# A change to a kernel

A Trainium2 kernel in raw Bass. Each change is traced through the code before it is run; then its result is given, and at the end why.

## The inputs

The reference program's inputs, by name, type and shape:

~~~text
L0_attn_x: float32 [8, 512, 128]
L0_attn_Wq: float32 [128, 128]
L0_attn_bq: float32 [128]
L0_attn_Wk: float32 [128, 128]
L0_attn_bk: float32 [128]
L0_attn_Wv: float32 [128, 128]
L0_attn_bv: float32 [128]
L0_attn_gamma: float32 [128]
L0_attn_beta: float32 [128]
L0_ffn_ln_scale: float32 [128]
L0_ffn_ln_bias: float32 [128]
L0_ffn_attn_w: float32 [128, 128]
L0_ffn_attn_b: float32 [128]
L0_ffn_gate_w: float32 [8, 128]
L0_ffn_w1: float32 [8, 128, 512]
L0_ffn_b1: float32 [8, 512]
L0_ffn_w2: float32 [8, 512, 128]
L0_ffn_b2: float32 [8, 128]
L0_ffn_next_w: float32 [128, 128]
L0_ffn_next_b: float32 [128]
~~~

## The kernel

This version passes the check below. Parts that the changes do not touch are left out, as marked.

~~~python
from contextlib import ExitStack
import concourse.bass as bass
from concourse import mybir
F32 = mybir.dt.float32
BF16 = mybir.dt.bfloat16
I32 = mybir.dt.int32
ALU = mybir.AluOpType
ACT = mybir.ActivationFunctionType
AX = mybir.AxisListType
P = 128
B, T, C = 8, 512, 128
HEADS, DH = 16, 8
E, HID = 8, 512
MB = 2
NT = B * T // P
# ... lines 16 to 23 stand in the diff
NG = HEADS // G
PARTS = 3
VW = DH + 1
SPLIT = PARTS * PARTS * DH
MROW = SPLIT
# ... lines 29 to 31 left out
TOP12 = -4096
class Tokens:
    def __init__(self, eng):
        self.eng, self.counts = eng, {}
    def next(self, sem, n=1):
        key = id(sem)
        count = self.counts.get(key, (sem, 0))[1] + n
        self.counts[key] = (sem, count)
        return count
    def settle(self):
        for sem, count in self.counts.values():
            self.eng.sem_inc(sem, -count)
        self.counts = {}
def rsqrt_newton(link, dve, y, t, a, steps):
    link(dve.tensor_scalar(t.bitcast(I32), a.bitcast(I32), 1, None, ALU.logical_shift_right))
    link(dve.tensor_scalar(y.bitcast(I32), t.bitcast(I32), -1, RSQRT_SEED, ALU.mult, ALU.add))
    for _ in range(steps):
        link(dve.tensor_tensor(t, y, y, ALU.mult))
        link(dve.tensor_tensor(t, t, a, ALU.mult))
        link(dve.tensor_scalar(t, t, -0.5, 1.5, ALU.mult, ALU.add))
        link(dve.tensor_tensor(y, y, t, ALU.mult))
def row_sum(link, add, total, s16, s8, s4, s2, src):
    link(add(s16, src[:, :, 0:16], src[:, :, 16:32], ALU.add))
    for k in range(2, 8):
        link(add(s16, s16, src[:, :, 16 * k:16 * k + 16], ALU.add))
    v = s16.rearrange("p n (a b l) -> p n a b l", a=2, b=2)
    link(add(s8, v[:, :, :, 0, :], v[:, :, :, 1, :], ALU.add))
    link(add(s4, s8[:, :, 0, :], s8[:, :, 1, :], ALU.add))
    v = s4.rearrange("p n (a b) -> p n a b", b=2)
    link(add(s2, v[:, :, :, 0], v[:, :, :, 1], ALU.add))
    link(add(total, s2[:, :, 0], s2[:, :, 1], ALU.add))
# ... lines 63 to 65 left out
def build_program(nc, ctx, x, wq, wk, wv, wattn, wnext, w1, w2, cols, rows, out):
    def sb(name, shape, dt=F32, where=ctx):
        return where.enter_context(nc.sbuf_tensor(name, shape, dt))
    def sem(name):
        return ctx.enter_context(nc.semaphore(name))
    x_tiles = x.rearrange("b (n p) c -> p (b n) c", p=P)
    out_tiles = out.rearrange("b (n p) c -> p (b n) c", p=P)
    parts_dram = nc.dram_tensor("parts_scratch", (B, 2, PARTS, DH, HEADS, T), BF16, kind="Internal").ap()
    mask_dram = nc.dram_tensor("mask_scratch", (NT, P), BF16, kind="Internal").ap()
    x_all = sb("x_all", [P, NT, C])
    xn_all = sb("xn_all", [P, NT, C])
    gate_all = sb("gate_all", [P, NT, C])
    v_all = sb("v_all", [P, NT, HEADS * VW])
    zero_all = sb("zero_all", [P, NT])
    live_all = sb("live_all", [P, NT])
    ident = sb("ident", [P, P])
    ident_b = sb("ident_b", [P, P], BF16)
    causal = sb("causal", [P, P], BF16)
    causalT = sb("causalT", [P, P], BF16)
    rows_sb = sb("rows_sb", [P, 4, C])
    banks = ctx.enter_context(nc.psum_tensor("banks", [P, 8, 512], F32))
    with ExitStack() as one:
        def s1(name, shape, dt=F32):
            return sb(name, shape, dt, one)
        wq_sb, wk_sb, wv_sb = s1("wq_sb", [P, C]), s1("wk_sb", [P, C]), s1("wv_sb", [P, C])
        wattn_sb, wnext_sb = s1("wattn_sb", [P, C]), s1("wnext_sb", [P, C])
        w1_sb = s1("w1_sb", [P, E, HID])
        w2_sb = s1("w2_sb", [P, E, HC, C])
        cols_sb = s1("cols_sb", [P, cols.shape[1]])
# ... lines 95 to 113 stand in the diff
        xaT = s1("xaT", [P, T])
        hid = s1("hid", [P, 2, HC, EC])
        eoT = s1("eoT", [P, T])
        full = s1("full", [P, 2, T])
        rest = s1("rest", [P, 2, T])
        parts = s1("parts", [P, 2, PARTS, T], BF16)
        gel = s1("gel", [P, T])
        tah = s1("tah", [P, T])
# ... lines 122 to 128 stand in the diff
        xn_ready, sums_ready = sem("xn_ready"), sem("sums_ready")
        xl_ready, xn_kept = sem("xl_ready"), sem("xn_kept")
        keep_ready = sem("keep_ready")
        norm_free = sem("norm_free")
        trx_done, trl_done = sem("trx_done"), sem("trl_done")
        q_done, k_done, v_done = sem("q_done"), sem("k_done"), sem("v_done")
        xa_done, h_done, eo_done, next_done = sem("xa_done"), sem("h_done"), sem("eo_done"), sem("next_done")
        xnT_ready, xlT_ready = sem("xnT_ready"), sem("xlT_ready")
        split_ready, mid_ready = sem("split_ready"), sem("mid_ready")
        xaP_ready, hid_ready, eoT_ready = sem("xaP_ready"), sem("hid_ready"), sem("eoT_ready")
        tah_ready, vb_free = sem("tah_ready"), sem("vb_free")
        rest_ready, low_ready = sem("rest_ready"), sem("low_ready")
        xaT_ready, gate_done = sem("xaT_ready"), sem("gate_done")
# ... lines 142 to 168 stand in the diff
                                dst = parts_dram[bass.ds(m * STEPS + n, 1), o, k].rearrange("b d h t -> (b h) d t")
                                sp.dma_start(dst, parts[:, o, k, :]).then_inc(parts_out[o], 16)
                    tok.settle()
                sp.wait_ge(maskT_ready, 1)
                sp.dma_start(mask_dram, maskT[:, :]).then_inc(mask_out, 16)
                sp.wait_ge(mask_out, 16)
            @block.gpsimd
            def _(pool):
                pool.memset(ident[:, :], 0.0).then_inc(blank, 1)
# ... lines 178 to 184 stand in the diff
                                       pattern=[[-1, P]], channel_multiplier=1).then_inc(blank, 1)
                pool.affine_select(out=causal[:, :], in_=causal[:, :], compare_op=ALU.is_ge, fill=-BIG, base=0,
                                   pattern=[[-1, P]], channel_multiplier=1).then_inc(blank, 1)
                pool.affine_select(out=causalT[:, :], in_=causalT[:, :], compare_op=ALU.is_ge, fill=-BIG, base=0,
                                   pattern=[[1, P]], channel_multiplier=-1).then_inc(blank, 1)
                pool.memset(v_all[:, :, :], 1.0).then_inc(blank, 1)
# ... lines 191 to 196 stand in the diff
                    pool.wait_ge(tah_ready, tok.next(tah_ready))
                    pool.tensor_tensor(tah[:, :], tah[:, :], gel[:, :], ALU.mult).then_inc(blank, 1)
                    pool.wait_ge(blank, 1)
                    pool.sem_inc(blank, -1)
                    pool.tensor_tensor(gate_all[:, bass.ds(m * (STEPS * TB) + n * TB, TB), :],
                                       rows3(tah), rows3(gel), ALU.add).then_inc(gate_done, 1)
                pool.sem_inc(blank, -10)
                with pool.Fori(0, MB) as m:
                    tok = Tokens(pool)
                    for n in range(STEPS):
                        for o in range(2):
                            pool.wait_ge(split_ready, tok.next(split_ready))
                            pool.tensor_tensor(rest[:, o, :], full[:, o, :], parts[:, o, 0, :],
                                               ALU.subtract).then_inc(rest_ready, 1)
                        pool.wait_ge(xaP_ready, tok.next(xaP_ready))
                        pool.tensor_tensor(xaT[:, :], xaP[:, :], xnT[:, n % 2, :], ALU.add).then_inc(xaT_ready, 1)
                        for o in range(2):
# ... lines 214 to 222 stand in the diff
                chain = [0]
                def link(ins):
                    chain[0] += 1
# ... lines 226 to 318 stand in the diff
                        act.activation(xnT[:, n % 2, :], banks[:, TRX, :], ACT.Copy).then_inc(xnT_ready, 1)
                        act.wait_ge(trl_done, tok.next(trl_done))
                        act.activation(xlT[:, :], banks[:, TRL, :], ACT.Identity, bias=ln_bias,
                                       scale=ln_scale).then_inc(xlT_ready, 1)
                    def gelu_out():
                        act.wait_ge(next_done, tok.next(next_done))
                        act.wait_ge(gate_done, tok.next(gate_done))
                        act.activation(gel[:, :], banks[:, VB, :], ACT.Gelu).then_inc(act_self, 1)
                        act.wait_ge(act_self, tok.next(act_self))
                        act.sem_inc(vb_free, 1)
                        act.activation(tah[:, :], gel[:, :], ACT.Tanh, scale=0.5).then_inc(tah_ready, 1)
# ... lines 330 to 349 stand in the diff
                                       banks[:, VB, :].rearrange("p (n h d) -> p n h d", n=TB, d=DH),
                                       ACT.Relu).then_inc(vb_free, 1)
                        for o in range(2):
                            act.wait_ge(rest_ready, tok.next(rest_ready))
                            act.activation(parts[:, o, 1, :], rest[:, o, :], ACT.Copy).then_inc(mid_ready, 1)
                        for h in range(2):
                            bank = H0B if h == 0 else QB
                            for j in range(HC):
                                if j % 2 == 0:
                                    act.wait_ge(h_done, tok.next(h_done))
                                ins = act.activation(hid[:, h, j, :],
# ... lines 361 to 372 stand in the diff
                               ACT.Copy).then_inc(maskT_ready, 1)
# ... lines 374 to 403 stand in the diff
                        xT = xnT[:, n % 2, :]
# ... lines 405 to 423 stand in the diff
                            pe.wait_ge(w_ffn_in, 32)
                        for h in range(2):
                            bank = H0B if h == 0 else QB
                            for j in range(HC):
                                ins = mm(banks[:, bank + j // 2, EC * (j % 2):EC * (j % 2) + EC],
# ... lines 429 to 431 left out
                                    ins.then_inc(h_done, 1)
                        for h in range(2):
                            pe.wait_ge(hid_ready, tok.next(hid_ready))
                            for j in range(HC):
# ... lines 436 to 442 stand in the diff
                             ident_b[:, :]).then_inc(maskT_done, 1)
    with ExitStack() as two:
        def s2b(name, shape, dt=F32):
            return sb(name, shape, dt, two)
        STACK = MROW + 1 + PARTS
        UNIT_DMAS = 16 * (PARTS + 3)
# ... lines 449 to 454 left out
        qx = s2b("qx", [P, NG, G, T], BF16)
        kx = s2b("kx", [P, NG, G, T], BF16)
# ... lines 457 to 478 left out
        slot_free = [sem(f"slot_free{g}") for g in range(NG)]
        mrow_in = [sem("mrow_in0"), sem("mrow_in1")]
        s_done, s_free = sem("s_done"), sem("s_free")
        mparts_ready, mt_done, mT_ready, misc_free = (sem(n) for n in (
            "mparts_ready", "mt_done", "mT_ready", "misc_free"))
        st_done, exp_done, p_free = sem("st_done"), sem("exp_done"), sem("p_free")
        ot_done, ots_ready, otr_done = sem("ot_done"), sem("ots_ready"), sem("otr_done")
        dve_self, act_self, pool_self = sem("dve_self2"), sem("act_self2"), sem("pool_self2")
        mx_ready, stats_ready, res_free, out_ready, out_stored, out_free = (sem(n) for n in (
            "mx_ready", "stats_ready", "res_free", "out_ready", "out_stored", "out_free"))
        with nc.Block() as block:
            @block.sync
            def _(sp):
                def load(b, g):
                    heads = slice(G * g, G * g + G)
                    for p in range(PARTS):
                        src = parts_dram[bass.ds(b, 1), 0, p, :, heads, :].rearrange("b d h t -> (b d) (h t)")
                        rows_p = slice(PARTS * DH * p, PARTS * DH * (p + 1))
                        sp.dma_start(qx[rows_p, g].rearrange("p h t -> p (h t)"),
                                     src.unsqueeze(0).broadcast_to([PARTS, DH, G * T])).then_inc(stack_in[g], 16)
                    src = parts_dram[bass.ds(b, 1), 1, :, :, heads, :].rearrange("b p d h t -> (b p d) (h t)")
                    sp.dma_start(kx[0:SPLIT, g].rearrange("p h t -> p (h t)"),
                                 src.unsqueeze(0).broadcast_to([PARTS, PARTS * DH, G * T])).then_inc(stack_in[g], 16)
                    src = mask_dram[bass.ds(b * TB, TB), :].rearrange("n t -> (n t)")
                    sp.dma_start(kx[MROW:MROW + 1, g],
                                 src.unsqueeze(0).unsqueeze(0).broadcast_to([1, G, T])).then_inc(stack_in[g], 16)
                    sp.dma_start(vg[:, g], v_all[:, bass.ds(b * TB, TB), G * VW * g:G * VW * (g + 1)]
                                 ).then_inc(stack_in[g], 16)
                def maxima(tok, g):
                    sp.wait_ge(mT_ready, tok.next(mT_ready))
                    sp.dma_start(qx[MROW + 1:STACK, g].rearrange("p h (n t) -> p (h n) t", t=P),
                                 mT[:, g % 2, :]).then_inc(mrow_in[g % 2], 16)
# ... lines 511 to 524 stand in the diff
                        store(tok, b)
                    tok.settle()
                def store(tok, b):
                    sp.wait_ge(out_ready, tok.next(out_ready))
                    sp.dma_start(out_tiles[:, bass.ds(b * TB, TB), :], mixed[:, :, :]).then_inc(out_stored, 16)
                    sp.wait_ge(out_stored, tok.next(out_stored, 16))
                    sp.sem_inc(out_free, 1)
                sp.wait_ge(filled, 1)
                sp.dma_start(qx[MROW:MROW + 1].rearrange("p g h t -> p (g h) t"),
                             ones_b[0:1, :].unsqueeze(1).broadcast_to([1, HEADS, T])).then_inc(ones_in, 16)
                sp.dma_start(kx[MROW + 1:STACK].rearrange("p g h t -> p (g h) t"),
                             ones_b[:, :].unsqueeze(1).broadcast_to([PARTS, HEADS, T])).then_inc(ones_in, 16)
                for g in range(NG):
# ... lines 538 to 546 left out
            def _(pool):
                pool.memset(ones_b[:, :], 1.0).then_inc(filled, 1)
                pool.sem_inc(out_free, 1)
                tt = pool.tensor_tensor
                def link(ins):
                    ins.then_inc(pool_self, 1)
                    pool.wait_ge(pool_self, 1)
                    pool.sem_inc(pool_self, -1)
                def maxima(tok, u):
                    pool.wait_ge(mx_ready, tok.next(mx_ready))
                    part = [mparts[:, u % 2, p] for p in range(PARTS)]
                    link(pool.tensor_scalar(mneg[:, 0], mx[:, u % 2].rearrange("p h n -> p (h n)"), -1.0, None, ALU.mult))
                    link(pool.tensor_copy(part[0], mneg[:, 0]))
                    link(tt(mneg[:, 1], mneg[:, 0], part[0], ALU.subtract))
                    link(pool.tensor_copy(part[1], mneg[:, 1]))
                    tt(part[2], mneg[:, 1], part[1], ALU.subtract).then_inc(mparts_ready, 1)
                def mix_out(tok, b):
                    at = bass.ds(b * TB, TB)
                    var, y = seed[:, 0], seed[:, 1]
# ... lines 566 to 598 left out
            def _(dve):
                chain = [0]
                def link(ins):
                    chain[0] += 1
                    ins.then_inc(dve_self, 1)
                    dve.wait_ge(dve_self, chain[0])
# ... lines 605 to 607 left out
                tt = dve.tensor_tensor
# ... lines 609 to 682 left out
            def _(act):
                def maxima(tok, u):
                    act.wait_ge(mt_done, tok.next(mt_done))
                    act.activation(mT[:, u % 2, :], banks[:, MISC, :].bitcast(BF16)[0:PARTS * G * TB, 0:P],
                                   ACT.Copy).then_inc(act_self, 1)
                    act.wait_ge(act_self, tok.next(act_self))
                    act.sem_inc(mT_ready, 1)
                    act.sem_inc(misc_free, 1)
                def output(tok):
                    act.wait_ge(ot_done, tok.next(ot_done))
                    act.activation(ots[:, :], banks[:, OT, :], ACT.Copy).then_inc(ots_ready, 1)
# ... lines 694 to 696 left out
                def batch(b, first, last):
                    tok = Tokens(act)
                    for g in range(NG):
                        for j, (k, heads) in enumerate(KCHUNKS):
                            act.wait_ge(st_done, tok.next(st_done))
                            if heads[0] == 0 and k < TB - 1:
                                act.wait_ge(p_free, tok.next(p_free))
                            act.activation(weights(k, heads[0], len(heads)),
                                           banks[:, ST0 + j % RING, 0:(T - P * k) * len(heads)],
# ... lines 706 to 712 stand in the diff
                    tok.settle()
                act.sem_inc(exp_done, RING)
                act.sem_inc(p_free, 3)
                tok = Tokens(act)
                maxima(tok, 0)
                tok.settle()
                batch(0, True, False)
                with act.Fori(1, B - 1) as b:
# ... lines 721 to 723 left out
            def _(pe):
                mm = pe.matmul
# ... lines 726 to 734 left out
                def maxima(tok, u):
                    pe.wait_ge(mparts_ready, tok.next(mparts_ready))
                    pe.wait_ge(misc_free, tok.next(misc_free))
                    pe.transpose(banks[:, MISC, :].bitcast(BF16)[0:PARTS * G * TB, 0:P],
                                 mparts[:, u % 2].rearrange("p a b -> p (a b)"), ident_b[:, :]).then_inc(mt_done, 1)
                def keys(tok, g, j, behind):
# ... lines 741 to 743 left out
                    for i, h in enumerate(heads):
# ... lines 745 to 747 left out
                        if j == 3 and i == 0 and behind:
                            ins.then_inc(slot_free[(g - 1) % NG], 1)
# ... lines 750 to 764 left out
                def batch(b, first, last):
                    tok = Tokens(pe)
                    for g in range(NG):
                        ahead = not (last and g >= NG - 2)
                        behind = not (first and g == 0)
                        prev = (g - 1) % NG
                        pe.wait_ge(mrow_in[g % 2], tok.next(mrow_in[g % 2], 16))
                        for j in range(NCH):
# ... lines 773 to 776 left out
                                values(g, 0)
                            if j == 10:
                                values(g, 1)
                            if ahead:
# ... lines 781 to 787 stand in the diff
                    if last:
                        pe.wait_ge(exp_done, tok.next(exp_done, RING))
                        values(NG - 1, TB - 2)
                        values(NG - 1, TB - 1)
                        outputs(tok)
                    tok.settle()
                pe.wait_ge(ones_in, 32)
                tok = Tokens(pe)
                for u in range(2):
                    pe.wait_ge(stack_in[u], tok.next(stack_in[u], UNIT_DMAS))
                    for c in range(NCH):
                        chunk(tok, u, c)
                        if (u, c) == (1, 5):
                            maxima(tok, 0)
# ... lines 802 to 832 left out
~~~

## The check

Each version is built for the chip and then run in the instruction-level simulator with its race detector on. The run must end, and the outputs must be finite and agree with the reference within bounds. A version can fail by a data race, a semaphore race, a deadlock, NaN or inf, wrong values, a read of memory that it has not written, or a refusal by the build. The simulator fills memory that was never written with NaN and refuses most reads of bytes that still belong to an earlier tile. The race detector takes semaphore waits and drains, with what follows from them, as order. Queue order serves between TensorE's matmuls and transposes, except in the row-tile case below; on another engine it does not order a compute instruction's write after an earlier compute instruction's read, whatever the distance. It also counts as data races, when nothing orders them, two engines on one PSUM bank and 32-partition quadrant, reads included; two matmuls from different row tiles of one tiling mode into one bank and quadrant; and two Pool instructions in which different Q7 cores both read or both write the same 16 partitions, the cores being counted from each operand's start partition. A wait on an engine's compute instruction covers its earlier compute instructions. Most reads of SBUF or PSUM bytes last written under another tensor's name are refused, padding included.

## Change 1, to the kernel above

~~~diff
--- before.py
+++ after.py
@@ -16,8 +16,7 @@
 TB = T // P
 STEPS = B // MB
 MT = NT // MB
-UT = 8
-UNITS = MT // UT
+GROUPS = ((0, TB), (TB, MT - TB), (MT, MT))
 EC = T // 2
 HC = HID // P
 G = 4
@@ -95,19 +94,22 @@
         bq, bk, ln_scale, ln_bias, attn_b = (cols_sb[:, k:k + 1] for k in range(5))
         b2 = [cols_sb[:, 5 + e:6 + e] for e in range(E)]
         b1 = [[cols_sb[:, 5 + E + HC * e + j:6 + E + HC * e + j] for j in range(HC)] for e in range(E)]
-        ones_row = s1("ones_row", [1, P])
+        ones_p = s1("ones_p", [P, P], BF16)
+        bias_rest = s1("bias_rest", [P, 2, C])
+        bias_part = s1("bias_part", [P, PARTS, 2, C], BF16)
+        bias_rows = s1("bias_rows", [P, 2, C], BF16)
         s16, s8, s4 = s1("s16", [P, MT, 16]), s1("s8", [P, MT, 2, 4]), s1("s4", [P, MT, 4])
         s2 = s1("s2", [P, MT, 2])
         win = s1("win", [P, MT, 4])
         small = s1("small", [P, 16, MT])
         cen = s1("cen", [P, MT, C])
         work = s1("work", [P, MT, C])
-        quo = s1("quo", [P, UT, C])
-        qhi = s1("qhi", [P, UT, C])
-        qlo = s1("qlo", [P, UT, C])
-        xn_st = s1("xn_st", [P, UNITS, UT, C])
-        xl_st = s1("xl_st", [P, UNITS, UT, C])
-        norm2 = s1("norm2", [P, UNITS, 2, UT])
+        quo = s1("quo", [P, TB, C])
+        qhi = s1("qhi", [P, TB, C])
+        qlo = s1("qlo", [P, TB, C])
+        xn_st = s1("xn_st", [P, STEPS, TB, C])
+        xl_st = s1("xl_st", [P, STEPS, TB, C])
+        norm2 = s1("norm2", [P, STEPS, 2, TB])
         xnT = s1("xnT", [P, 2, T])
         xlT = s1("xlT", [P, T])
         xaP = s1("xaP", [P, T])
@@ -122,7 +124,9 @@
         mask_b = s1("mask_b", [P, NT], BF16)
         maskT = s1("maskT", [NT, P], BF16)
         TRX, TRL, QB, KB, VB, XB, H0B = range(7)
-        x_in = [sem(f"x_in{k}") for k in range(MB * UNITS)]
+        x_in = [sem(f"x_in{k}") for k in range(len(GROUPS))]
+        rows_in, bias_ready = sem("rows_in"), sem("bias_ready")
+        var_ready, pool_self = sem("var_ready"), sem("pool_self")
         w_in, w_ffn_in = sem("w_in"), sem("w_ffn_in")
         blank, consts = sem("blank"), sem("consts")
         dve_self, act_self = sem("dve_self"), sem("act_self")
@@ -142,27 +146,42 @@
         parts_out = [sem("q_parts_out"), sem("k_parts_out")]
         mask_ready, maskT_done, maskT_ready, mask_out = (sem(n) for n in (
             "mask_ready", "maskT_done", "maskT_ready", "mask_out"))
+        mean, var, a, y, t, s, sh, sl, r, nr, rem, v2, y2 = (small[:, k, :] for k in range(13))
+        def variances(link, eng, group):
+            t0, n = group
+            at = slice(t0 % MT, t0 % MT + n)
+            xg, tt = x_all[:, t0:t0 + n, :], eng.tensor_tensor
+            row_sum(link, tt, mean[:, at], s16[:, at, :], s8[:, at, :, :], s4[:, at, :], s2[:, at, :], xg)
+            link(eng.tensor_scalar(mean[:, at], mean[:, at], 1.0 / C, None, ALU.mult))
+            link(tt(cen[:, at, :], xg, mean[:, at].unsqueeze(2).broadcast_to([P, n, C]), ALU.subtract))
+            link(tt(work[:, at, :], cen[:, at, :], cen[:, at, :], ALU.mult))
+            v = work[:, at, :].rearrange("p n (w k) -> p n w k", k=32)
+            link(tt(win[:, at, :], v[:, :, :, 0], v[:, :, :, 1], ALU.add))
+            for k in range(2, 32):
+                link(tt(win[:, at, :], win[:, at, :], v[:, :, :, k], ALU.add))
+            link(tt(var[:, at], win[:, at, 0], win[:, at, 1], ALU.add))
+            link(tt(var[:, at], var[:, at], win[:, at, 2], ALU.add))
+            link(tt(var[:, at], var[:, at], win[:, at, 3], ALU.add))
+            link(eng.tensor_scalar(a[:, at], var[:, at], 1.0 / C, 1e-5, ALU.mult, ALU.add))
         with nc.Block() as block:
             @block.sync
             def _(sp):
-                for k in range(MB * UNITS):
-                    rows_k = slice(k * UT, (k + 1) * UT)
-                    sp.dma_start(x_all[:, rows_k, :], x_tiles[:, rows_k, :]).then_inc(x_in[k], 16)
-                    if k == 0:
+                for k, (t0, n) in enumerate(GROUPS):
+                    sp.dma_start(x_all[:, t0:t0 + n, :], x_tiles[:, t0:t0 + n, :]).then_inc(x_in[k], 16)
+                    if k == 1:
+                        sp.dma_start(rows_sb[:, :, :],
+                                     rows.unsqueeze(0).broadcast_to([P, 4, C])).then_inc(rows_in, 16)
                         for dst, src in ((wq_sb, wq), (wk_sb, wk), (wattn_sb, wattn), (wv_sb, wv), (wnext_sb, wnext)):
                             sp.dma_start(dst[:, :], src).then_inc(w_in, 16)
                         sp.dma_start(cols_sb[:, :], cols).then_inc(w_in, 16)
-                        sp.dma_start(rows_sb[:, :, :], rows.unsqueeze(0).broadcast_to([P, 4, C])).then_inc(w_in, 16)
                 sp.dma_start(w1_sb[:, :, :], w1.rearrange("e d h -> d e h")).then_inc(w_ffn_in, 16)
                 sp.dma_start(w2_sb[:, :, :, :].rearrange("p e j d -> p (e j) d"),
                              w2.rearrange("e (j p) d -> p (e j) d", p=P)).then_inc(w_ffn_in, 16)
                 with sp.Fori(0, MB) as m:
                     tok = Tokens(sp)
                     for n in range(STEPS):
-                        if n % 2 == 0:
-                            sp.wait_ge(keep_ready, tok.next(keep_ready))
-                            sp.dma_start(xn_all[:, bass.ds(m * MT + UT * (n // 2), UT), :],
-                                         xn_st[:, n // 2]).then_inc(xn_kept, 16)
+                        sp.wait_ge(keep_ready, tok.next(keep_ready))
+                        sp.dma_start(xn_all[:, bass.ds(m * MT + TB * n, TB), :], xn_st[:, n]).then_inc(xn_kept, 16)
                         for o in range(2):
                             sp.wait_ge(low_ready, tok.next(low_ready))
                             for k in range(PARTS):
@@ -178,7 +197,7 @@
                 pool.memset(ident_b[:, :], 0.0).then_inc(blank, 1)
                 pool.memset(causal[:, :], 0.0).then_inc(blank, 1)
                 pool.memset(causalT[:, :], 0.0).then_inc(blank, 1)
-                pool.memset(ones_row[:, :], 1.0).then_inc(blank, 1)
+                pool.memset(ones_p[:, :], 1.0).then_inc(blank, 1)
                 pool.wait_ge(blank, 5)
                 for t in (ident, ident_b):
                     pool.affine_select(out=t[:, :], in_=t[:, :], compare_op=ALU.not_equal, fill=1.0, base=0,
@@ -191,6 +210,27 @@
                 pool.wait_ge(blank, 10)
                 pool.sem_inc(consts, 2)
                 pool.sem_inc(gate_done, 1)
+                chain = [0]
+                def link(ins):
+                    chain[0] += 1
+                    ins.then_inc(pool_self, 1)
+                    pool.wait_ge(pool_self, chain[0])
+                pool.wait_ge(x_in[1], 16)
+                variances(link, pool, GROUPS[1])
+                pool.sem_inc(var_ready, 1)
+                pool.wait_ge(rows_in, 16)
+                left = rows_sb[:, 0:2, :]
+                for p in range(PARTS):
+                    link(pool.tensor_copy(bias_part[:, p], left))
+                    if p + 1 < PARTS:
+                        link(pool.tensor_tensor(bias_rest[:, :, :], left, bias_part[:, p], ALU.subtract))
+                        left = bias_rest[:, :, :]
+                for p in range(PARTS):
+                    on_p = ident_b[:, p:p + 1].unsqueeze(2).broadcast_to([P, 2, C])
+                    link(pool.tensor_tensor(bias_part[:, p], bias_part[:, p], on_p, ALU.mult))
+                link(pool.tensor_tensor(bias_rows[:, :, :], bias_part[:, 0], bias_part[:, 1], ALU.add))
+                link(pool.tensor_tensor(bias_rows[:, :, :], bias_rows[:, :, :], bias_part[:, 2], ALU.add))
+                pool.sem_inc(bias_ready, 1)
                 def rows3(t):
                     return t[:, :].rearrange("p (n c) -> p n c", c=C)
                 def gate(tok, m, n):
@@ -214,9 +254,7 @@
                             pool.wait_ge(mid_ready, tok.next(mid_ready))
                             pool.tensor_tensor(parts[:, o, 2, :], rest[:, o, :], parts[:, o, 1, :],
                                                ALU.subtract).then_inc(low_ready, 1)
-                        if n > 0:
-                            gate(tok, m, n - 1)
-                    gate(tok, m, STEPS - 1)
+                        gate(tok, m, n)
                     tok.settle()
             @block.vector
             def _(dve):
@@ -226,93 +264,101 @@
                     ins.then_inc(dve_self, 1)
                     dve.wait_ge(dve_self, chain[0])
                 tt = dve.tensor_tensor
-                mean, var, a, y, t, s, sh, sl, r, nr, rem, v2, y2 = (small[:, k, :] for k in range(13))
-                for k in range(MB * UNITS):
-                    dve.wait_ge(x_in[k], 16)
-                dve.sem_inc(xn_kept, 16 * UNITS)
-                with dve.Fori(0, MB) as m:
-                    tok = Tokens(dve)
-                    xm = x_all[:, bass.ds(m * MT, MT), :]
-                    row_sum(link, tt, mean, s16[:, :, :], s8[:, :, :, :], s4[:, :, :], s2[:, :, :], xm)
-                    link(dve.tensor_scalar(mean, mean, 1.0 / C, None, ALU.mult))
-                    link(tt(cen[:, :, :], xm, mean.unsqueeze(2).broadcast_to([P, MT, C]), ALU.subtract))
-                    link(tt(work[:, :, :], cen[:, :, :], cen[:, :, :], ALU.mult))
-                    v = work[:, :, :].rearrange("p n (w k) -> p n w k", k=32)
-                    link(tt(win[:, :, :], v[:, :, :, 0], v[:, :, :, 1], ALU.add))
-                    for k in range(2, 32):
-                        link(tt(win[:, :, :], win[:, :, :], v[:, :, :, k], ALU.add))
-                    link(tt(var, win[:, :, 0], win[:, :, 1], ALU.add))
-                    link(tt(var, var, win[:, :, 2], ALU.add))
-                    link(tt(var, var, win[:, :, 3], ALU.add))
-                    link(dve.tensor_scalar(a, var, 1.0 / C, 1e-5, ALU.mult, ALU.add))
-                    rsqrt_newton(link, dve, y, t, a, 3)
-                    link(tt(s, a, y, ALU.mult))
-                    link(dve.tensor_scalar(sh.bitcast(I32), s.bitcast(I32), TOP12, None, ALU.bitwise_and))
-                    link(tt(sl, s, sh, ALU.subtract))
-                    link(tt(t, sh, sh, ALU.mult))
-                    link(tt(rem, a, t, ALU.subtract))
-                    link(tt(t, sh, sl, ALU.mult))
-                    link(dve.scalar_tensor_tensor(out=rem, in0=t, scalar=-2.0, in1=rem, op0=ALU.mult, op1=ALU.add))
-                    link(tt(t, sl, sl, ALU.mult))
-                    link(tt(rem, rem, t, ALU.subtract))
-                    link(tt(t, rem, y, ALU.mult))
-                    link(dve.scalar_tensor_tensor(out=s, in0=t, scalar=0.5, in1=s, op0=ALU.mult, op1=ALU.add))
-                    link(dve.tensor_scalar(sh.bitcast(I32), s.bitcast(I32), TOP12, None, ALU.bitwise_and))
-                    link(tt(sl, s, sh, ALU.subtract))
-                    link(dve.reciprocal(r, s))
-                    link(dve.tensor_scalar(nr, r, -1.0, None, ALU.mult))
-                    for u in range(UNITS):
-                        tiles = slice(UT * u, UT * u + UT)
-                        cu, wu = cen[:, tiles, :], work[:, tiles, :]
-                        link(tt(quo[:, :, :], cu, r[:, tiles].unsqueeze(2).broadcast_to([P, UT, C]), ALU.mult))
-                        link(dve.tensor_scalar(qhi[:, :, :].bitcast(I32), quo[:, :, :].bitcast(I32), TOP12, None, ALU.bitwise_and))
-                        link(tt(qlo[:, :, :], quo[:, :, :], qhi[:, :, :], ALU.subtract))
-                        dve.wait_ge(norm_free, tok.next(norm_free))
-                        dve.wait_ge(xn_kept, tok.next(xn_kept, 16))
-                        xs = xn_st[:, u]
-                        for in0, by, in1, op, dst in (
-                                (qhi, sh, cu, ALU.subtract, wu), (qlo, sh, wu, ALU.add, wu),
-                                (qhi, sl, wu, ALU.add, wu), (qlo, sl, wu, ALU.add, wu),
-                                (wu, nr, quo, ALU.add, xs)):
-                            for k in range(UT):
-                                at = UT * u + k
-                                ins = dve.scalar_tensor_tensor(out=dst[:, k, :], in0=in0[:, k, :], scalar=by[:, at:at + 1],
-                                                               in1=in1[:, k, :], op0=ALU.mult, op1=op)
-                            link(ins)
-                        dve.sem_inc(xn_ready, 1)
-                        dve.sem_inc(keep_ready, 1)
-                        if u == 0:
-                            link(dve.tensor_scalar(v2, var, 1.0 / C, None, ALU.mult))
-                            link(tt(v2, v2, r, ALU.mult))
-                            link(tt(v2, v2, r, ALU.mult))
-                            link(dve.tensor_scalar(v2, v2, 1e-5, None, ALU.add))
-                            rsqrt_newton(link, dve, y2, t, v2, 3)
-                        row_sum(link, tt, rem[:, tiles], s16[:, tiles, :], s8[:, tiles, :, :], s4[:, tiles, :], s2[:, tiles, :], xs)
-                        link(dve.scalar_tensor_tensor(out=norm2[:, u, 1], in0=rem[:, tiles], scalar=-1.0 / C,
-                                                      in1=y2[:, tiles], op0=ALU.mult, op1=ALU.mult))
-                        link(dve.tensor_copy(norm2[:, u, 0], y2[:, tiles]))
-                        dve.sem_inc(sums_ready, 1)
-                        link(dve.tensor_scalar(zero_all[:, bass.ds(m * MT + UT * u, UT)], rem[:, tiles], 0.0, None,
-                                               ALU.is_equal))
-                    tok.settle()
-                    dve.sem_inc(dve_self, -chain[0])
-                    chain[0] = 0
+                def roots(group):
+                    at = slice(group[0] % MT, group[0] % MT + group[1])
+                    a_, y_, t_, s_, sh_, sl_, r_, nr_, rem_ = (v[:, at] for v in (a, y, t, s, sh, sl, r, nr, rem))
+                    rsqrt_newton(link, dve, y_, t_, a_, 3)
+                    link(tt(s_, a_, y_, ALU.mult))
+                    link(dve.tensor_scalar(sh_.bitcast(I32), s_.bitcast(I32), TOP12, None, ALU.bitwise_and))
+                    link(tt(sl_, s_, sh_, ALU.subtract))
+                    link(tt(t_, sh_, sh_, ALU.mult))
+                    link(tt(rem_, a_, t_, ALU.subtract))
+                    link(tt(t_, sh_, sl_, ALU.mult))
+                    link(dve.scalar_tensor_tensor(out=rem_, in0=t_, scalar=-2.0, in1=rem_, op0=ALU.mult, op1=ALU.add))
+                    link(tt(t_, sl_, sl_, ALU.mult))
+                    link(tt(rem_, rem_, t_, ALU.subtract))
+                    link(tt(t_, rem_, y_, ALU.mult))
+                    link(dve.scalar_tensor_tensor(out=s_, in0=t_, scalar=0.5, in1=s_, op0=ALU.mult, op1=ALU.add))
+                    link(dve.tensor_scalar(sh_.bitcast(I32), s_.bitcast(I32), TOP12, None, ALU.bitwise_and))
+                    link(tt(sl_, s_, sh_, ALU.subtract))
+                    link(dve.reciprocal(r_, s_))
+                    link(dve.tensor_scalar(nr_, r_, -1.0, None, ALU.mult))
+                def quotients(n, again):
+                    tiles = slice(TB * n, TB * n + TB)
+                    cu, wu = cen[:, tiles, :], work[:, tiles, :]
+                    link(tt(quo[:, :, :], cu, r[:, tiles].unsqueeze(2).broadcast_to([P, TB, C]), ALU.mult))
+                    link(dve.tensor_scalar(qhi[:, :, :].bitcast(I32), quo[:, :, :].bitcast(I32), TOP12, None, ALU.bitwise_and))
+                    link(tt(qlo[:, :, :], quo[:, :, :], qhi[:, :, :], ALU.subtract))
+                    if again:
+                        dve.wait_ge(norm_free, n + 1)
+                        dve.wait_ge(xn_kept, 16 * (n + 1))
+                    for in0, by, in1, op, dst in (
+                            (qhi, sh, cu, ALU.subtract, wu), (qlo, sh, wu, ALU.add, wu),
+                            (qhi, sl, wu, ALU.add, wu), (qlo, sl, wu, ALU.add, wu),
+                            (wu, nr, quo, ALU.add, xn_st[:, n])):
+                        for k in range(TB):
+                            at = TB * n + k
+                            ins = dve.scalar_tensor_tensor(out=dst[:, k, :], in0=in0[:, k, :], scalar=by[:, at:at + 1],
+                                                           in1=in1[:, k, :], op0=ALU.mult, op1=op)
+                        link(ins)
+                    dve.sem_inc(xn_ready, 1)
+                    dve.sem_inc(keep_ready, 1)
+                def second_roots(group):
+                    at = slice(group[0] % MT, group[0] % MT + group[1])
+                    link(dve.tensor_scalar(v2[:, at], var[:, at], 1.0 / C, None, ALU.mult))
+                    link(tt(v2[:, at], v2[:, at], r[:, at], ALU.mult))
+                    link(tt(v2[:, at], v2[:, at], r[:, at], ALU.mult))
+                    link(dve.tensor_scalar(v2[:, at], v2[:, at], 1e-5, None, ALU.add))
+                    rsqrt_newton(link, dve, y2[:, at], t[:, at], v2[:, at], 3)
+                def sums(m, n):
+                    tiles = slice(TB * n, TB * n + TB)
+                    row_sum(link, tt, rem[:, tiles], s16[:, tiles, :], s8[:, tiles, :, :], s4[:, tiles, :],
+                            s2[:, tiles, :], xn_st[:, n])
+                    link(dve.scalar_tensor_tensor(out=norm2[:, n, 1], in0=rem[:, tiles], scalar=-1.0 / C,
+                                                  in1=y2[:, tiles], op0=ALU.mult, op1=ALU.mult))
+                    link(dve.tensor_copy(norm2[:, n, 0], y2[:, tiles]))
+                    dve.sem_inc(sums_ready, 1)
+                    at = m * MT + TB * n
+                    link(dve.tensor_scalar(zero_all[:, at:at + TB], rem[:, tiles], 0.0, None, ALU.is_equal))
+                dve.wait_ge(x_in[0], 16)
+                variances(link, dve, GROUPS[0])
+                roots(GROUPS[0])
+                quotients(0, False)
+                second_roots(GROUPS[0])
+                sums(0, 0)
+                dve.wait_ge(var_ready, 1)
+                roots(GROUPS[1])
+                quotients(1, False)
+                second_roots(GROUPS[1])
+                sums(0, 1)
+                for n in range(2, STEPS):
+                    quotients(n, False)
+                    sums(0, n)
+                dve.wait_ge(x_in[2], 16)
+                variances(link, dve, GROUPS[2])
+                roots(GROUPS[2])
+                quotients(0, True)
+                second_roots(GROUPS[2])
+                sums(1, 0)
+                for n in range(1, STEPS):
+                    quotients(n, True)
+                    sums(1, n)
                 link(dve.tensor_scalar(live_all[:, :], zero_all[:, :], -1.0, 1.0, ALU.mult, ALU.add))
                 dve.tensor_scalar(mask_b[:, :], zero_all[:, :], -BIG, None, ALU.mult).then_inc(mask_ready, 1)
             @block.scalar
             def _(act):
-                act.wait_ge(w_in, 16 * 7)
+                act.wait_ge(w_in, 16 * 6)
                 act.wait_ge(consts, 1)
                 act.sem_inc(vb_free, 1)
                 act.sem_inc(parts_out[0], 16 * PARTS)
                 act.sem_inc(parts_out[1], 16 * PARTS)
                 with act.Fori(0, MB) as m:
                     tok = Tokens(act)
-                    def second_norm(u):
+                    def second_norm(n):
                         act.wait_ge(sums_ready, tok.next(sums_ready))
-                        for k in range(UT):
-                            ins = act.activation(xl_st[:, u, k, :], xn_st[:, u, k, :], ACT.Identity,
-                                                 bias=norm2[:, u, 1, k:k + 1], scale=norm2[:, u, 0, k:k + 1])
+                        for k in range(TB):
+                            ins = act.activation(xl_st[:, n, k, :], xn_st[:, n, k, :], ACT.Identity,
+                                                 bias=norm2[:, n, 1, k:k + 1], scale=norm2[:, n, 0, k:k + 1])
                         ins.then_inc(xl_ready, 1)
                     def norm_out(n):
                         act.wait_ge(trx_done, tok.next(trx_done))
@@ -330,20 +376,14 @@
                     second_norm(0)
                     norm_out(0)
                     for n in range(STEPS):
-                        if n == 1:
-                            second_norm(1)
                         for o, bias, done in ((0, bq, q_done), (1, bk, k_done)):
                             act.wait_ge(done, tok.next(done))
                             act.wait_ge(parts_out[o], tok.next(parts_out[o], 16 * PARTS))
                             act.activation(full[:, o, :], banks[:, QB + o, :], ACT.Relu, bias=bias)
                             act.activation(parts[:, o, 0, :], banks[:, QB + o, :], ACT.Relu,
                                            bias=bias).then_inc(split_ready, 1)
-                        if n > 0:
-                            gelu_out()
                         act.wait_ge(xa_done, tok.next(xa_done))
                         act.activation(xaP[:, :], banks[:, XB, :], ACT.Identity, bias=attn_b).then_inc(xaP_ready, 1)
-                        if n + 1 < STEPS:
-                            norm_out(n + 1)
                         act.wait_ge(v_done, tok.next(v_done))
                         at = bass.ds(m * (STEPS * TB) + n * TB, TB)
                         act.activation(v_all[:, at, :].rearrange("p n (h w) -> p n h w", w=VW)[:, :, :, 0:DH],
@@ -361,12 +401,16 @@
                                                      banks[:, bank + j // 2, EC * (j % 2):EC * (j % 2) + EC],
                                                      ACT.Gelu, bias=b1[2 * n + h][j])
                             ins.then_inc(hid_ready, 1)
+                        if n + 1 < STEPS:
+                            second_norm(n + 1)
                         act.wait_ge(eo_done, tok.next(eo_done))
                         for h in range(2):
                             ins = act.activation(eoT[:, EC * h:EC * h + EC], banks[:, XB, EC * h:EC * h + EC],
                                                  ACT.Identity, bias=b2[2 * n + h])
                         ins.then_inc(eoT_ready, 1)
-                    gelu_out()
+                        if n + 1 < STEPS:
+                            norm_out(n + 1)
+                        gelu_out()
                     tok.settle()
                 act.wait_ge(maskT_done, 1)
                 act.activation(maskT[:, :], banks[:, TRX, :].bitcast(BF16)[0:NT, 0:P],
@@ -374,30 +418,28 @@
             @block.tensor
             def _(pe):
                 mm = pe.matmul
-                pe.wait_ge(w_in, 16 * 7)
+                pe.wait_ge(w_in, 16 * 6)
                 pe.wait_ge(consts, 2)
-                pe.sem_inc(norm_free, UNITS)
+                pe.wait_ge(bias_ready, 1)
                 with pe.Fori(0, MB) as m:
                     tok = Tokens(pe)
                     def transposes(n):
-                        u, k0 = n // 2, TB * (n % 2)
                         for ready, rows_u, bank, done in ((xn_ready, xn_st, TRX, trx_done),
                                                           (xl_ready, xl_st, TRL, trl_done)):
-                            if n % 2 == 0:
-                                pe.wait_ge(ready, tok.next(ready))
+                            pe.wait_ge(ready, tok.next(ready))
                             for k in range(TB):
-                                ins = pe.transpose(banks[:, bank, P * k:P * k + P], rows_u[:, u, k0 + k, :],
-                                                   ident[:, :])
+                                ins = pe.transpose(banks[:, bank, P * k:P * k + P], rows_u[:, n, k, :], ident[:, :])
                             ins.then_inc(done, 1)
-                    def bias_row(out, row):
-                        return mm(out, ones_row[:, :], rows_sb[0:1, row, :], start=False, stop=True)
+                    def bias_first(row):
+                        mm(banks[:, VB, :], ones_p[:, :], bias_rows[:, row:row + 1, :].broadcast_to([P, TB, C]),
+                           start=True, stop=False)
                     def next_product():
                         pe.wait_ge(eoT_ready, tok.next(eoT_ready))
                         pe.wait_ge(vb_free, tok.next(vb_free))
+                        bias_first(1)
                         for k in range(TB):
-                            o = banks[:, VB, P * k:P * k + P]
-                            mm(o, eoT[:, P * k:P * k + P], wnext_sb[:, :], start=True, stop=False)
-                            ins = bias_row(o, 1)
+                            ins = mm(banks[:, VB, P * k:P * k + P], eoT[:, P * k:P * k + P], wnext_sb[:, :],
+                                     start=False, stop=(k == TB - 1))
                         ins.then_inc(next_done, 1)
                     transposes(0)
                     for n in range(STEPS):
@@ -405,19 +447,15 @@
                         pe.wait_ge(xnT_ready, tok.next(xnT_ready))
                         mm(banks[:, QB, :], wq_sb[:, :], xT, start=True, stop=True).then_inc(q_done, 1)
                         mm(banks[:, KB, :], wk_sb[:, :], xT, start=True, stop=True).then_inc(k_done, 1)
-                        if n > 0:
-                            next_product()
                         pe.wait_ge(xlT_ready, tok.next(xlT_ready))
                         mm(banks[:, XB, :], wattn_sb[:, :], xlT[:, :], start=True, stop=True).then_inc(xa_done, 1)
-                        if n + 1 < STEPS:
-                            transposes(n + 1)
                         pe.wait_ge(vb_free, tok.next(vb_free))
+                        bias_first(0)
                         for k in range(TB):
-                            o = banks[:, VB, P * k:P * k + P]
-                            ins = mm(o, xT[:, P * k:P * k + P], wv_sb[:, :], start=True, stop=False)
-                            if k == 0 and n % 2 == 0:
+                            ins = mm(banks[:, VB, P * k:P * k + P], xT[:, P * k:P * k + P], wv_sb[:, :],
+                                     start=False, stop=(k == TB - 1))
+                            if k == 0:
                                 ins.then_inc(norm_free, 1)
-                            ins = bias_row(o, 0)
                         ins.then_inc(v_done, 1)
                         pe.wait_ge(xaT_ready, tok.next(xaT_ready))
                         if n == 0:
@@ -436,7 +474,9 @@
                                 ins = mm(banks[:, XB, EC * h:EC * h + EC], w2_sb[:, 2 * n + h, j, :],
                                          hid[:, h, j, :], start=(j == 0), stop=(j == HC - 1))
                         ins.then_inc(eo_done, 1)
-                    next_product()
+                        if n + 1 < STEPS:
+                            transposes(n + 1)
+                        next_product()
                     tok.settle()
                 pe.wait_ge(mask_ready, 1)
                 pe.transpose(banks[:, TRX, :].bitcast(BF16)[0:NT, 0:P], mask_b[:, :],
@@ -511,14 +551,14 @@
                 def batch(b, first, last):
                     tok = Tokens(sp)
                     for g in range(NG):
-                        if not (last and g == NG - 1):
-                            maxima(tok, (g + 1) % NG)
                         if g > 0 and not last:
                             sp.wait_ge(slot_free[g - 1], tok.next(slot_free[g - 1]))
                             load(b + 1, g - 1)
                         if g == 0 and not first:
                             sp.wait_ge(slot_free[NG - 1], tok.next(slot_free[NG - 1]))
                             load(b, NG - 1)
+                        if not (last and g == NG - 1):
+                            maxima(tok, (g + 1) % NG)
                         if g == 3 and not first:
                             store(tok, b - 1)
                     if last:
@@ -706,7 +746,7 @@
                                            ACT.Exp, scale=SCALE).then_inc(exp_done, 1)
                             if j == 2 and not (first and g == 0):
                                 output(tok)
-                            if j == 5 and not (last and g == NG - 1):
+                            if j == 4 and not (last and g == NG - 1):
                                 maxima(tok, g + 1)
                     if last:
                         output(tok)
@@ -781,7 +821,7 @@
                                 if j == 0:
                                     pe.wait_ge(stack_in[(g + 2) % NG], tok.next(stack_in[(g + 2) % NG], UNIT_DMAS))
                                 chunk(tok, g + 2, j)
-                            if j == 5 and not (last and g == NG - 1):
+                            if j == 4 and not (last and g == NG - 1):
                                 maxima(tok, g + 1)
                             if j == 7 and behind:
                                 outputs(tok)
~~~

### Trace

1. The hunks in order.
- Constants: UT/UNITS become GROUPS (0,4), (4,12), (16,16). With B=8, MB=2: TB=4, STEPS=4, NT=32, MT=16.
- Buffers: `ones_row` becomes bf16 `ones_p`; `bias_rest`, `bias_part`, `bias_rows` are new; `quo/qhi/qlo` are halved; `xn_st/xl_st/norm2` are cut per step.
- Semaphores: three `x_in`, `rows_in`, `bias_ready`, `var_ready`, `pool_self`.
- `variances` is shared; SP loads by group and keeps `xn_st` every step.
- Pool computes group 1 variances and bias pieces, and gates in the same step.
- DVE is unrolled without a Fori.
- ACT and PE: second norm per step, `gelu_out` at the step's end, bias first in bank VB.
- Stage two: SP loads before `maxima`; ACT and PE `maxima` move from j 5 to 4.

2. Space. The quotient buffers fall from 3*4096 to 3*2048 bytes. New are 256+1024+1536+512 bytes, less `ones_row`'s 512. `xn_st` stays at 4*4*128 floats. The total shrinks.

3. Loads. `w_in` receives five weights plus `cols`, so 16*6 is exact. `rows_sb` has its own `rows_in`, waited by Pool before `left` is read. PE no longer reads `rows_sb`. GROUPS cover tiles 0..3, 4..15, 16..31. Each has its wait: DVE on `x_in[0]`, Pool on `x_in[1]`, DVE on `x_in[2]`.

4. Can Pool and DVE collide in the shared scratch? Pool's group has `at` = 4:16 in `mean`, `s16`, `s8`, `s4`, `s2`, `cen`, `work`, `win`, `var`, `a`. Before `dve.wait_ge(var_ready, 1)`, DVE touches only 0:4 of these. Pool links every instruction, then raises `var_ready`. The third group rewrites 0:16 after that wait, with DVE's own reads linked. Disjoint or ordered.

5. Pool operands. All lie in SBUF and start at partition 0, so each core keeps its 16 partitions. `blank` still counts 5 memsets, then 10. `pool_self` waits climb through about 49 links of `variances`, then 3+2+3+2 for the bias, with no reset needed outside a loop.

6. Bias values. p=0: part0=bf16(row), rest=row-part0. p=1: part1=bf16(rest), rest-=part1. p=2: part2=bf16(rest). The multiply by `ident_b[:, p:p+1]` leaves piece p only on partition p. After the sums, `bias_rows` has three nonzero partitions, zeros below. A `ones_p` stationary sums them onto all 128 output rows. Three bf16 pieces carry the fp32 value. PE waits `bias_ready`, and `consts` for `ones_p`.

7. Does one `start=True` over the bank serve four slices? The matmul writes all 512 columns with step-0 repetition of 128, which is 4*128=512, one bank. By the Trainium skill's PSUM page it clears and then sets the bits over its output, and matmuls without `first_mm` add. The four products with `start=False` therefore each add to the bias, and `stop` is set on k=3. The product's value is right. Output `[P,512]` against moving `[P,4,128]` has equal element counts; whether the builder also compares rank is not printed.

8. `norm_free` by hand. PE increments at k=0 of each step: 1..4 in m=0, 5..8 in m=1, never lowered. DVE waits n+1 before rewriting `xn_st[:, n]`. That matmul follows `transposes(n)` on PE, which waited `xl_ready`, so ACT's reads of `xn_st` and `norm2` slot n are also behind it. ACT's next write of `xl_st[:, n]` follows `sums_ready`, hence the same wait.

9. `xn_kept` waits 16, 32, 48, 64. Can another DMA's increments meet the wait for 16? SP may issue DMA n+1 before DMA n lands, and the Trainium skill's DMA page warns that shared counts can be filled early. Earlier, the first wait of the second trip needed init 32 + 16 with the second keep possibly in flight. This exposure now spans four DMAs. In practice SP issues DMA n+1 only after step n's two `low_ready`, a whole split later. This stays a residual risk rather than a closed line.

10. The step order, for a deadlock. ACT step 0: q and k splits, xaP, v Relu, mid parts, hid, `second_norm(1)`, eoT, `norm_out(1)`, `gelu_out`. PE: q, k, xa, v, ffn, eo, `transposes(1)`, `next_product`. `transposes(1)` needs `xl_ready`, given before ACT waits `eo_done`. `norm_out(1)` needs those transposes, and `gelu_out` needs `next_done`. ACT asks `gate_done` 1, the initial one, at n=0; at n=3 it asks 4, after three gates. Pool's `gate(n)` waits `tah_ready` after `low_ready`, and ACT never needs Pool between them. At n=3 the transposes and norm are skipped on both sides. `vb_free`: waits 1..8, one initial plus two per step. No cycle.

11. Bank and buffer reuse in that order. TRX and TRL are rewritten after `xnT_ready`/`xlT_ready`. QB/KB are rewritten for h=1 after `xaT_ready`, behind ACT's reads, and for the next q after `hid_ready`. XB for the next xa follows `eoT_ready`. `xlT` is rewritten after `trl_done`, behind the xa matmul. `xnT[:, (n+1)%2]` had its Pool reader behind `xaT_ready`. `gel` is guarded by `gate_done`. Each is ordered.

12. DVE's second half. `quotients(0,True)` needs `norm_free` 1 from m=0, given without any m=1 data. `quotients(3,True)` needs 4 and `xn_kept` 64, both from m=0. ACT's first m=1 wait is then served. Slots in `zero_all` run 0,4,...,28, covering 32. `keep_ready`: four per m on each side. DVE's chain ends near 416; the Trainium skill does not give a semaphore's ceiling.

13. End of stage one. Final xn and parts DMAs have no own wait in the printed lines, but SP issues the mask DMA after them and waits `mask_out`. The diff leaves that sequence in place.

14. Stage two, SP. Does `load` before `maxima` block? `slot_free[(g-1)%NG]` is raised in `keys` at j=3; the `maxima(g+1)` transpose is at j=4. PE needs `mrow_in` only at unit g+1. Slot 3's load at g=0 comes before PE's `chunk` at g=1. For the last batch no load is pending after g=0. No loop closes.

15. ACT and PE both move `maxima` to j=4, keeping it after ACT's output at 2 and before PE's outputs at 7. The data comes from chunks of unit g+1, issued one unit earlier. Lines 773 to 776 and the DVE body are left out, so exact stage-two waits are not provable.

16. Weighing. No certain fault was found. The riskiest new access is DVE's rewrite of `xn_st[:, n]` in the second half, held by `dve.wait_ge(norm_free, n + 1)` and `dve.wait_ge(xn_kept, 16 * (n + 1))`. The shared DMA count and the mixed-rank matmul are the remaining doubts. The forecast is that the version passes.

Verdict before the run: it passes the check (chance of passing: 79 in 100).

### Result

The version failed with a semaphore race.

~~~text
SemaphoreRace: DVE (I-1205) waits for semaphore $116 xn_kept >= 16, which can be met by SP (I-78) (incremented it to 16) and also by SP (I-78) (incremented it to 16), SP (I-122) (incremented it to 32), SP (I-210) (incremented it to 64): on hardware the wait may pass after either.
~~~

## Trying a fix

Step 9 found it: the DVE wait `xn_kept >= 16` means slot 0, yet SP's later keep (I-122, raising it to 32) adds to the same semaphore unordered with I-78. Each `xn_st[:, n]` slot needs its own count, which cures all four waits.

~~~diff
--- before.py
+++ after.py
@@ -132,5 +132,6 @@
         dve_self, act_self = sem("dve_self"), sem("act_self")
         xn_ready, sums_ready = sem("xn_ready"), sem("sums_ready")
-        xl_ready, xn_kept = sem("xl_ready"), sem("xn_kept")
+        xl_ready = sem("xl_ready")
+        xn_kept = [sem(f"xn_kept{n}") for n in range(STEPS)]
         keep_ready = sem("keep_ready")
         norm_free = sem("norm_free")
@@ -182,5 +183,5 @@
                     for n in range(STEPS):
                         sp.wait_ge(keep_ready, tok.next(keep_ready))
-                        sp.dma_start(xn_all[:, bass.ds(m * MT + TB * n, TB), :], xn_st[:, n]).then_inc(xn_kept, 16)
+                        sp.dma_start(xn_all[:, bass.ds(m * MT + TB * n, TB), :], xn_st[:, n]).then_inc(xn_kept[n], 16)
                         for o in range(2):
                             sp.wait_ge(low_ready, tok.next(low_ready))
@@ -292,5 +293,5 @@
                     if again:
                         dve.wait_ge(norm_free, n + 1)
-                        dve.wait_ge(xn_kept, 16 * (n + 1))
+                        dve.wait_ge(xn_kept[n], 16)
                     for in0, by, in1, op, dst in (
                             (qhi, sh, cu, ALU.subtract, wu), (qlo, sh, wu, ALU.add, wu),
~~~

Each semaphore gets 16 from the first trip's keep of its slot. The second trip's keep follows `keep_ready`, which DVE raises after the wait, so its increment is ordered. Three more semaphores are used; `$116` for `xn_kept` suggests room below 256. No bytes or waits on other engines change. The remaining risk is a fault hidden until now, most likely in the stage-two move of `maxima` beside left-out lines. Chance of passing: 82 in 100.

The patched version passed the check.

The run confirms that one count per slot removes the race and that no other fault shows in the check; the patched version was not run on a chip. The patch cures the fault: the first keep DMA of slot n alone can supply its 16. It adds no wait and costs only three more semaphores. The stage-two moves of `maxima` passed together with the rest, so no run proves them alone.

## Why change 1 failed

Among DMA increments of one semaphore, one that a wait does not count must be ordered after the wait or after the increments it counts. The Trainium skill's DMA page gives the reason: engines finish independently, so later completions can fill the count. By that page a chip is exposed too: DVE could rewrite `xn_st[:, 0]` while its DMA still reads, perhaps rarely; not run.

The trace in hindsight. Step 9 went wrong after finding the shared count: it let "a whole split later" stand in for an order. Step n's `low_ready` reports Pool's subtraction, not the landed keep DMA of that step, and SP waits on no `xn_kept`.

In the earlier kernel two keep DMAs per trip, two steps apart, shared the count, and the second trip's first wait needed the 16 of only one of them beyond the initial 32. What spared that kernel in the check is not established, and its pass proves nothing about the chip.

Step 12 took the 64 for `quotients(3,True)` to come from m=0. The first trip can supply it, which rules out a deadlock there. But DVE has by then raised `keep_ready` for slots 0 to 2 of the second trip, and the keep DMA of slot 0 could also count towards it.

Step 16 then named `xn_kept` as a line that holds the rewrite, although step 9 had left it open. The mixed-rank matmul that step 16 also doubted stands unchanged in the patched version, which passed.

To carry over. When several DMAs raise one semaphore and a wait asks for less than their total, list every increment that may already have arrived. Unless a completion wait or another order separates them, an intermediate multiple of 16 does not say which DMA has landed.
